# Software-pipeline rework of the DLRM tower: separate dense transpose, three-deep table splitting done in place, re-banked layer PSUM, and a new order of stages and transposes

A Trainium2 kernel in raw Bass, reviewed for correctness before it was run.

## The reference

~~~python
import numpy as np
import jax
import jax.numpy as jnp
def _softmax(x, axis=-1):
    return jax.nn.softmax(x, axis=axis)
def _gelu(x):
    return jax.nn.gelu(x, approximate=True)
def _silu(x):
    return jax.nn.silu(x)
def _sigmoid(x):
    return jax.nn.sigmoid(x)
def _layernorm(x, axis=-1, eps=1e-05):
    m = jnp.mean(x, axis=axis, keepdims=True)
    v = jnp.var(x, axis=axis, keepdims=True)
    return (x - m) / jnp.sqrt(v + eps)
def _scatter_add(tgt, idx, src, axis=0):
    return tgt.at[idx].add(src)
def _segment_sum(src, seg, n):
    return jax.ops.segment_sum(src, seg, n)
kernel_name = 'mk_dlrm_tower_d1_rec_r8_986b79'
def setup_inputs(seed: int=0):
    np.random.seed(seed)
    _w = jnp.asarray
    def _rec_inputs():
        import jax
        import jax.numpy as jnp
        _tk = jax.random.key(seed)
        ids = jnp.stack([jax.random.randint(jax.random.fold_in(_tk, 200 + f), (512,), 0, v, jnp.int32) for f, v in enumerate([1000, 12500, 1000, 1000, 125000, 1000, 12500, 1000, 12500, 12500, 1250, 1250, 1250, 1250, 12500, 1250, 1250, 1000, 12500, 1250, 1000, 1250, 12500, 1250, 1000, 1000])], axis=1)
        tbl_0 = 0.05 * jax.random.normal(jax.random.fold_in(_tk, 500 + 0), (1000, 128), jnp.float32)
        tbl_1 = 0.05 * jax.random.normal(jax.random.fold_in(_tk, 500 + 1), (12500, 128), jnp.float32)
        tbl_2 = 0.05 * jax.random.normal(jax.random.fold_in(_tk, 500 + 2), (1000, 128), jnp.float32)
        tbl_3 = 0.05 * jax.random.normal(jax.random.fold_in(_tk, 500 + 3), (1000, 128), jnp.float32)
        tbl_4 = 0.05 * jax.random.normal(jax.random.fold_in(_tk, 500 + 4), (125000, 128), jnp.float32)
        tbl_5 = 0.05 * jax.random.normal(jax.random.fold_in(_tk, 500 + 5), (1000, 128), jnp.float32)
        tbl_6 = 0.05 * jax.random.normal(jax.random.fold_in(_tk, 500 + 6), (12500, 128), jnp.float32)
        tbl_7 = 0.05 * jax.random.normal(jax.random.fold_in(_tk, 500 + 7), (1000, 128), jnp.float32)
        tbl_8 = 0.05 * jax.random.normal(jax.random.fold_in(_tk, 500 + 8), (12500, 128), jnp.float32)
        tbl_9 = 0.05 * jax.random.normal(jax.random.fold_in(_tk, 500 + 9), (12500, 128), jnp.float32)
        tbl_10 = 0.05 * jax.random.normal(jax.random.fold_in(_tk, 500 + 10), (1250, 128), jnp.float32)
        tbl_11 = 0.05 * jax.random.normal(jax.random.fold_in(_tk, 500 + 11), (1250, 128), jnp.float32)
        tbl_12 = 0.05 * jax.random.normal(jax.random.fold_in(_tk, 500 + 12), (1250, 128), jnp.float32)
        tbl_13 = 0.05 * jax.random.normal(jax.random.fold_in(_tk, 500 + 13), (1250, 128), jnp.float32)
        tbl_14 = 0.05 * jax.random.normal(jax.random.fold_in(_tk, 500 + 14), (12500, 128), jnp.float32)
        tbl_15 = 0.05 * jax.random.normal(jax.random.fold_in(_tk, 500 + 15), (1250, 128), jnp.float32)
        tbl_16 = 0.05 * jax.random.normal(jax.random.fold_in(_tk, 500 + 16), (1250, 128), jnp.float32)
        tbl_17 = 0.05 * jax.random.normal(jax.random.fold_in(_tk, 500 + 17), (1000, 128), jnp.float32)
        tbl_18 = 0.05 * jax.random.normal(jax.random.fold_in(_tk, 500 + 18), (12500, 128), jnp.float32)
        tbl_19 = 0.05 * jax.random.normal(jax.random.fold_in(_tk, 500 + 19), (1250, 128), jnp.float32)
        tbl_20 = 0.05 * jax.random.normal(jax.random.fold_in(_tk, 500 + 20), (1000, 128), jnp.float32)
        tbl_21 = 0.05 * jax.random.normal(jax.random.fold_in(_tk, 500 + 21), (1250, 128), jnp.float32)
        tbl_22 = 0.05 * jax.random.normal(jax.random.fold_in(_tk, 500 + 22), (12500, 128), jnp.float32)
        tbl_23 = 0.05 * jax.random.normal(jax.random.fold_in(_tk, 500 + 23), (1250, 128), jnp.float32)
        tbl_24 = 0.05 * jax.random.normal(jax.random.fold_in(_tk, 500 + 24), (1000, 128), jnp.float32)
        tbl_25 = 0.05 * jax.random.normal(jax.random.fold_in(_tk, 500 + 25), (1000, 128), jnp.float32)
        _rk = jax.random.fold_in(_tk, 7)
        r_dense_features = -0.000520686 + 1.00062 * jax.random.normal(jax.random.fold_in(_rk, 101), (512, 128), jnp.float32)
        W_top1 = 0.0405887 * jax.random.normal(jax.random.fold_in(_tk, 801), (607, 512), jnp.float32)
        W_top2 = 0.0441942 * jax.random.normal(jax.random.fold_in(_tk, 802), (512, 256), jnp.float32)
        W_top3 = 0.0625 * jax.random.normal(jax.random.fold_in(_tk, 803), (256, 1), jnp.float32)
        b_top1 = jnp.zeros((512,), jnp.float32)
        b_top2 = jnp.zeros((256,), jnp.float32)
        return (r_dense_features, ids, tbl_0, tbl_1, tbl_2, tbl_3, tbl_4, tbl_5, tbl_6, tbl_7, tbl_8, tbl_9, tbl_10, tbl_11, tbl_12, tbl_13, tbl_14, tbl_15, tbl_16, tbl_17, tbl_18, tbl_19, tbl_20, tbl_21, tbl_22, tbl_23, tbl_24, tbl_25, W_top1, b_top1, W_top2, b_top2, W_top3)
    r_dense_features, ids, tbl_0, tbl_1, tbl_2, tbl_3, tbl_4, tbl_5, tbl_6, tbl_7, tbl_8, tbl_9, tbl_10, tbl_11, tbl_12, tbl_13, tbl_14, tbl_15, tbl_16, tbl_17, tbl_18, tbl_19, tbl_20, tbl_21, tbl_22, tbl_23, tbl_24, tbl_25, W_top1, b_top1, W_top2, b_top2, W_top3 = _rec_inputs()
    def _L0_rec_setup():
        import jax, jax.numpy as jnp
        import numpy as np
        NUM_SPARSE = 26
        EMBED_DIM = 128
        BATCH = 2048
        key = jax.random.key(seed)
        k1, k2 = jax.random.split(key)
        dense_features = jax.random.normal(k1, (BATCH, EMBED_DIM), dtype=jnp.float32)
        sparse_features = jax.random.normal(k2, (BATCH, NUM_SPARSE, EMBED_DIM), dtype=jnp.float32)
        return {'dense_features': dense_features, 'sparse_features': sparse_features}
    _L0_rec_all = _L0_rec_setup()
    _L0_rec_in = {k: v for k, v in _L0_rec_all.items() if k in ()}
    del _L0_rec_all
    return {'r_dense_features': r_dense_features, 'ids': ids, 'tbl_0': tbl_0, 'tbl_1': tbl_1, 'tbl_2': tbl_2, 'tbl_3': tbl_3, 'tbl_4': tbl_4, 'tbl_5': tbl_5, 'tbl_6': tbl_6, 'tbl_7': tbl_7, 'tbl_8': tbl_8, 'tbl_9': tbl_9, 'tbl_10': tbl_10, 'tbl_11': tbl_11, 'tbl_12': tbl_12, 'tbl_13': tbl_13, 'tbl_14': tbl_14, 'tbl_15': tbl_15, 'tbl_16': tbl_16, 'tbl_17': tbl_17, 'tbl_18': tbl_18, 'tbl_19': tbl_19, 'tbl_20': tbl_20, 'tbl_21': tbl_21, 'tbl_22': tbl_22, 'tbl_23': tbl_23, 'tbl_24': tbl_24, 'tbl_25': tbl_25, 'W_top1': W_top1, 'b_top1': b_top1, 'W_top2': W_top2, 'b_top2': b_top2, 'W_top3': W_top3}
def reference(r_dense_features, ids, tbl_0, tbl_1, tbl_2, tbl_3, tbl_4, tbl_5, tbl_6, tbl_7, tbl_8, tbl_9, tbl_10, tbl_11, tbl_12, tbl_13, tbl_14, tbl_15, tbl_16, tbl_17, tbl_18, tbl_19, tbl_20, tbl_21, tbl_22, tbl_23, tbl_24, tbl_25, W_top1, b_top1, W_top2, b_top2, W_top3):
    import jax
    import jax.numpy as jnp
    def _L0_rec_ref(dense_features, sparse_features):
        import jax, jax.numpy as jnp
        import numpy as np
        NUM_SPARSE = 26
        EMBED_DIM = 128
        BATCH = 2048
        F = NUM_SPARSE + 1
        combined = jnp.concatenate([dense_features[:, None, :], sparse_features], axis=1)
        interactions = jnp.einsum('bfd,bgd->bfg', combined, combined)
        iu, ju = jnp.triu_indices(F, k=1)
        interactions_flat = interactions[:, iu, ju]
        return jnp.concatenate([dense_features, interactions_flat], axis=1)
    e = jnp.stack([tbl_0[ids[:, 0]], tbl_1[ids[:, 1]], tbl_2[ids[:, 2]], tbl_3[ids[:, 3]], tbl_4[ids[:, 4]], tbl_5[ids[:, 5]], tbl_6[ids[:, 6]], tbl_7[ids[:, 7]], tbl_8[ids[:, 8]], tbl_9[ids[:, 9]], tbl_10[ids[:, 10]], tbl_11[ids[:, 11]], tbl_12[ids[:, 12]], tbl_13[ids[:, 13]], tbl_14[ids[:, 14]], tbl_15[ids[:, 15]], tbl_16[ids[:, 16]], tbl_17[ids[:, 17]], tbl_18[ids[:, 18]], tbl_19[ids[:, 19]], tbl_20[ids[:, 20]], tbl_21[ids[:, 21]], tbl_22[ids[:, 22]], tbl_23[ids[:, 23]], tbl_24[ids[:, 24]], tbl_25[ids[:, 25]]], axis=1)
    z = _L0_rec_ref(r_dense_features, e)
    z = z.reshape(z.shape[0], -1)
    h = jnp.concatenate([z, r_dense_features], axis=1)
    h = jnp.maximum(h @ W_top1 + b_top1, 0.0)
    h = jnp.maximum(h @ W_top2 + b_top2, 0.0)
    y = h @ W_top3
    return y
_drawn_inputs = setup_inputs
def setup_inputs(seed=0):
    import zlib
    import numpy as np
    out = dict(_drawn_inputs(seed))
    spreads = {'b_top1': (0.0, 0.1), 'b_top2': (0.0, 0.1)}
    factors = {}
    for name, (base, spread) in spreads.items():
        noise = np.random.default_rng([zlib.crc32(name.encode()), seed]).standard_normal(out[name].shape)
        drawn = base * np.exp(spread * noise) if base else spread * noise
        out[name] = jnp.asarray(drawn.astype(out[name].dtype))
    for name, factor in factors.items():
        out[name] = (out[name] * factor).astype(out[name].dtype)
    return out
~~~

## The kernel before

This version passed the check below.

~~~python
from contextlib import ExitStack
import concourse.bass as bass
from concourse import mybir
F32 = mybir.dt.float32
BF16 = mybir.dt.bfloat16
F16 = mybir.dt.float16
I32 = mybir.dt.int32
U32 = mybir.dt.uint32
ALU = mybir.AluOpType
ACT = mybir.ActivationFunctionType
P = 128
Q = 32
QUADS = P // Q
SLOTS = 32
GROUP = 4
RESIDENT = 6
PARTS = 3
BANKS = 2
BANK = 512
TABLES = 3
CHUNKS = 7
def dlrm_tower(nc, dense, ids, small_ids, small, tables, w1_dense, w1_pairs, w2, vectors, out):
    B, D = dense.shape
    F = len(small) + 1 + len(tables)
    TILES = B // P
    N1, N2 = w1_dense.shape[2], w2.shape[2]
    C1, C2 = N1 // P, N2 // P
    G = QUADS * CHUNKS
    GROUPS = [range(g, min(g + GROUP, F)) for g in range(RESIDENT, F, GROUP)]
    NG = len(GROUPS)
    UNITS = 4
    UQ = Q // UNITS
    LAST = TILES - 1
    V = small[0].shape[0]
    VP = next(p for p in range(P, 0, -1) if V % p == 0)
    VC = V // VP
    assert C1 == 4 and NG - 3 + 1 == C1 and C2 == 2 and D == P and F <= G and UQ * 2 * G <= BANK and NG == 6 and TILES * P == 512 and V <= 2048
    with ExitStack() as ctx:
        def sb(name, shape, dt=F32):
            return ctx.enter_context(nc.sbuf_tensor(name, shape, dt))
        def ps(name, shape):
            return ctx.enter_context(nc.psum_tensor(name, shape, F32))
        def sem(name):
            return ctx.enter_context(nc.semaphore(name))
        ids_sb = sb("ids_sb", [P, TILES, F - 1], I32)
        dense_sb = sb("dense_sb", [P, TILES, D])
        rows = sb("rows", [P, TILES, len(tables), D])
        cols = sb("cols", [P, TILES, P, SLOTS])
        pairs = sb("pairs", [P, 2, CHUNKS, P])
        identity = sb("identity", [P, P])
        table = sb("table", [VP, TABLES, VC, D])
        residue = sb("residue", [VP, VC, D])
        parts = sb("parts", [VP, 2, PARTS, VC, D], BF16)
        onehot = sb("onehot", [VP, 2, VC, TILES * P], BF16)
        ids_wide = sb("ids_wide", [P, 2, TILES * P], I32)
        ids16 = sb("ids16", [P, 2, TILES * P], F16)
        row_index = sb("row_index", [VP, VC], I32)
        row_number = sb("row_number", [VP, VC])
        w1d = sb("w1d", [P, 2, N1])
        w1ds = sb("w1ds", [P, N1])
        w1p = sb("w1p", [P, CHUNKS, N1])
        w2s = sb("w2s", [P, C1, N2])
        vec = sb("vec", [P, C1 + C2 + C2])
        h1 = sb("h1", [P, C1, P])
        h2 = sb("h2", [P, C2, P])
        y = sb("y", [1, B])
        b1, b2, w3 = vec[:, 0:C1], vec[:, C1:C1 + C2], vec[:, C1 + C2:C1 + 2 * C2]
        y_tiles = y[:, :].rearrange("o (q k t) -> o t k q", k=QUADS, t=TILES)
        turned = ps("turned", [P, BANKS, GROUP, P])
        gram = ps("gram", [P, 2, BANK])
        layer_ps = ps("layer_ps", [P, 2, 4 * P])
        found_ps = [gram[:, j, :] for j in range(2)]
        h1_ps = [layer_ps[:, n // 2, n % 2 * P:(n % 2 + 1) * P] for n in range(C1)]
        h2_ps = [layer_ps[:, m, 2 * P:3 * P] for m in range(C2)]
        y_ps = layer_ps[0:1, 0, 3 * P:4 * P]
        ids_landed = sem("ids_landed")
        dense_landed = sem("dense_landed")
        table_landed = [sem(f"table_landed{j}") for j in range(RESIDENT)]
        row_index_ready = sem("row_index_ready")
        row_number_ready = sem("row_number_ready")
        wide_landed = [sem(f"wide_landed{j}") for j in range(RESIDENT)]
        ids16_ready = sem("ids16_ready")
        onehot_ready = sem("onehot_ready")
        high_ready = sem("high_ready")
        residue_ready = sem("residue_ready")
        middle_ready = sem("middle_ready")
        low_ready = sem("low_ready")
        found = sem("found")
        found_copied = sem("found_copied")
        gathered = [[sem(f"gathered{t}_{k}") for k in range(NG)] for t in range(TILES)]
        w1d_landed = sem("w1d_landed")
        w1p_landed = sem("w1p_landed")
        w2_landed = sem("w2_landed")
        vec_landed = sem("vec_landed")
        identity_zeroed = sem("identity_zeroed")
        identity_ready = sem("identity_ready")
        cols_zeroed = sem("cols_zeroed")
        w1d_summed = sem("w1d_summed")
        group_turned = [sem(f"group_turned{b}") for b in range(BANKS)]
        group_copied = [sem(f"group_copied{b}") for b in range(BANKS)]
        unit_done = sem("unit_done")
        unit_moved = [sem(f"unit_moved_{e}") for e in ("act", "dve")]
        h1_done = [sem(f"h1_done_{e}") for e in ("act", "dve")]
        h1_relued = [sem(f"h1_relued_{e}") for e in ("act", "dve")]
        h2_done = [sem(f"h2_done_{e}") for e in ("act", "dve")]
        h2_relued = [sem(f"h2_relued_{e}") for e in ("act", "dve")]
        y_done = sem("y_done")
        y_copied = sem("y_copied")
        y_stored = sem("y_stored")
        def bank(t, k):
            return (t * NG + k) % BANKS
        def uses(t, k, b):
            return (t * NG + k + BANKS - 1 - b) // BANKS
        def beside_lookup(j):
            k = 2 * (j - (RESIDENT - NG // 2))
            return range(k, k + 2) if k >= 0 else range(0)
        def beside_stage(k):
            return {NG - 2: range(0), NG - 1: range(0), NG: range(NG - 2, NG)}.get(k, range(k, k + 1))
        block = ctx.enter_context(nc.Block())
        @block.sync
        def _(sp):
            sp.dma_start(ids_sb[:], ids.rearrange("(p t) f -> p t f", t=TILES)).then_inc(ids_landed, 16)
            for j in range(RESIDENT):
                if j >= 2:
                    sp.wait_ge(ids16_ready, j - 1)
                sp.dma_start(ids_wide[:, j % 2], small_ids[j:j + 1, :].to_broadcast([P, TILES * P])).then_inc(wide_landed[j], 16)
                if j >= TABLES:
                    sp.wait_ge(residue_ready, j - TABLES + 1)
                rows_of = small[j].rearrange("(p c) d -> p c d", c=VC)
                for p0, p1 in ((0, VP // 16 * 16), (VP // 16 * 16, VP)):
                    sp.dma_start(table[p0:p1, j % TABLES], rows_of[p0:p1]).then_inc(table_landed[j], 16)
            sp.dma_start(dense_sb[:], dense.rearrange("(p t) d -> p t d", t=TILES)).then_inc(dense_landed, 16)
            sp.wait_ge(found, 1)
            sp.dma_start(w1d[:], w1_dense).then_inc(w1d_landed, 16)
            sp.dma_start(vec[:], vectors).then_inc(vec_landed, 16)
            sp.dma_start(w1p[:], w1_pairs).then_inc(w1p_landed, 16)
            sp.dma_start(w2s[:], w2).then_inc(w2_landed, 16)
            sp.wait_ge(y_copied, TILES)
            sp.dma_start(out.rearrange("b o -> o b"), y[:]).then_inc(y_stored, 16)
            sp.wait_ge(y_stored, 16)
        @block.gpsimd
        def _(pool):
            pool.memset(identity[:], 0.0).then_inc(identity_zeroed, 1)
            pool.wait_ge(identity_zeroed, 1)
            pool.affine_select(out=identity[:], in_=identity[:], compare_op=ALU.not_equal, fill=1.0, base=0,
                               pattern=[[-1, P]], channel_multiplier=1).then_inc(identity_ready, 1)
            pool.iota(row_index[:], pattern=[[1, VC]], base=0, channel_multiplier=VC).then_inc(row_index_ready, 1)
            pool.wait_ge(ids_landed, 16)
            for t in range(TILES):
                for k in range(NG):
                    for f in GROUPS[k]:
                        n = f - RESIDENT - 1
                        if n >= 0:
                            pool.indirect_dma_start(
                                rows[:, t, n, :], None, tables[n], bass.IndirectOffsetOnAxis(
                                    ap=ids_sb[:, t, f - 1:f].bitcast(U32), axis=0)
                            ).then_inc(gathered[t][k], 16)
        @block.tensor
        def _(pe):
            def transposes(t, k):
                b = bank(t, k)
                if t == 0 and k == 0:
                    pe.wait_ge(dense_landed, 16)
                pe.wait_ge(gathered[t][k], 16 * (len(GROUPS[k]) - (k == 0)))
                if uses(t, k, b) > 0:
                    pe.wait_ge(group_copied[b], uses(t, k, b))
                for n, f in enumerate(GROUPS[k]):
                    row = dense_sb[:, t, :] if f == RESIDENT else rows[:, t, f - RESIDENT - 1, :]
                    last = pe.transpose(turned[:, b, n, :], row, identity[:])
                last.then_inc(group_turned[b], 1)
            def look_up(j):
                if j >= 2:
                    pe.wait_ge(found_copied, j - 1)
                for part, ready in enumerate((high_ready, middle_ready, low_ready)):
                    pe.wait_ge(ready, j + 1)
                    for c in range(VC):
                        if part == 0:
                            pe.wait_ge(onehot_ready, VC * j + c + 1)
                        last = pe.matmul(found_ps[j % 2], parts[:, j % 2, part, c, :], onehot[:, j % 2, c, :],
                                         start=(part == 0 and c == 0), stop=(part == PARTS - 1 and c == VC - 1))
                last.then_inc(found, 1)
            def wait_for_cols(t, groups):
                for b in range(BANKS):
                    pe.wait_ge(group_copied[b], uses(t, groups, b))
            def gram_units(t, u0, u1):
                for u in range(u0, u1):
                    if UNITS * t + u >= 2:
                        for moved in unit_moved:
                            pe.wait_ge(moved, UNITS * t + u - 1)
                    for q in range(u * UQ, (u + 1) * UQ):
                        at = q % UQ * 2 * G
                        for k in (0, 2):
                            two = cols[:, t, QUADS * q + k:QUADS * q + k + 2, :]
                            last = pe.matmul(gram[Q * k:Q * (k + 2), u % 2, at:at + 2 * G], two.rearrange("d k f -> d (k f)"),
                                             two[:, :, 0:G], start=True, stop=True)
                    last.then_inc(unit_done, 1)
            def layer1(n, weights, rhs, start=False, stop=False):
                return pe.matmul(h1_ps[n], weights[:, n * P:(n + 1) * P], rhs,
                                 start=start and n % 2 == 0, stop=stop, skip_group_check=True)
            def layer1_dense(t):
                pe.wait_ge(w1d_summed, 1)
                if t > 0:
                    pe.wait_ge(y_copied, t)
                for n in range(C1):
                    layer1(n, w1ds, cols[:, t, :, RESIDENT].rearrange("d (q k) -> d k q", k=QUADS), start=True)
            def layer1_pairs(t, n):
                pe.wait_ge(w1p_landed, 16)
                for c in range(CHUNKS):
                    last = layer1(n, w1p[:, c, :], pairs[:, t % 2, c, :], stop=(c == CHUNKS - 1))
                if n % 2 == 1:
                    last.then_inc(h1_done[n // 2], 1)
            def layer2(t):
                pe.wait_ge(w2_landed, 16)
                for m in range(C2):
                    for n in range(C1):
                        if m == 0 and n % 2 == 0:
                            pe.wait_ge(h1_relued[n // 2], t + 1)
                        last = pe.matmul(h2_ps[m], w2s[:, n, m * P:(m + 1) * P], h1[:, n, :],
                                         start=(n == 0), stop=(n == C1 - 1))
                    last.then_inc(h2_done[m], 1)
            def layer3(t):
                pe.wait_ge(vec_landed, 16)
                for m in range(C2):
                    pe.wait_ge(h2_relued[m], t + 1)
                    last = pe.matmul(y_ps, w3[:, m:m + 1], h2[:, m, :], start=(m == 0), stop=(m == C2 - 1))
                last.then_inc(y_done, 1)
            def stage(s, k):
                if k == 0:
                    if s == 0:
                        pe.wait_ge(cols_zeroed, 1)
                        pe.wait_ge(found_copied, RESIDENT)
                    if s > 0:
                        layer2(s - 1)
                    wait_for_cols(s, NG)
                    gram_units(s, 0, 1)
                    if s > 0:
                        layer3(s - 1)
                    gram_units(s, 1, 2)
                if k == 1:
                    gram_units(s, 2, 4)
                if k == 2:
                    layer1_dense(s)
                if k == 3:
                    for moved in unit_moved:
                        pe.wait_ge(moved, UNITS * (s + 1))
                if k >= 3:
                    layer1_pairs(s, k - 3)
            pe.wait_ge(identity_ready, 1)
            for j in range(RESIDENT):
                for k in beside_lookup(j):
                    transposes(0, k)
                look_up(j)
            for s in range(TILES):
                for k in range(NG + 1):
                    stage(s, k)
                    if s + 1 < TILES:
                        for g in beside_stage(k):
                            transposes(s + 1, g)
            layer2(TILES - 1)
            layer3(TILES - 1)
        def copy_group(eng, copy, t, k):
            b = bank(t, k)
            eng.wait_ge(group_turned[b], uses(t, k, b) + 1)
            f0, n = GROUPS[k][0], len(GROUPS[k])
            copy(cols[:, t, :, f0:f0 + n].rearrange("d b f -> d f b"),
                 turned[:, b, 0:n, :]).then_inc(group_copied[b], 1)
        def move_units(eng, copy, t, e, u0, u1):
            for u in range(u0, u1):
                eng.wait_ge(unit_done, UNITS * t + u + 1)
                unit = gram[:, u % 2, 0:UQ * 2 * G].rearrange("f (q n) -> f q n", n=2 * G)
                for quad in (2 * e, 2 * e + 1):
                    for j in range(QUADS):
                        g = quad % 2 * G + CHUNKS * j
                        last = copy(pairs[Q * j:Q * (j + 1), t % 2, :, Q * quad + u * UQ:Q * quad + (u + 1) * UQ],
                                    unit[Q * quad:Q * (quad + 1), :, g:g + CHUNKS].rearrange("f q c -> f c q"))
                last.then_inc(unit_moved[e], 1)
        @block.scalar
        def _(act):
            def relu_h1(t):
                act.wait_ge(vec_landed, 16)
                act.wait_ge(h1_done[0], t + 1)
                for n in range(2):
                    last = act.activation(h1[:, n, :], h1_ps[n], ACT.Relu, bias=b1[:, n:n + 1])
                last.then_inc(h1_relued[0], 1)
            def relu_h2(t):
                act.wait_ge(h2_done[0], t + 1)
                act.activation(h2[:, 0, :], h2_ps[0], ACT.Relu, bias=b2[:, 0:1]).then_inc(h2_relued[0], 1)
            def convert_ids(j):
                act.wait_ge(wide_landed[j], 16)
                if j >= 2:
                    act.wait_ge(onehot_ready, VC * (j - 1))
                act.copy(ids16[:, j % 2, :], ids_wide[:, j % 2, :]).then_inc(ids16_ready, 1)
            def split_table(j):
                act.wait_ge(table_landed[j], 32)
                if j >= 2:
                    act.wait_ge(found, j - 1)
                act.copy(parts[:, j % 2, 0], table[:, j % TABLES]).then_inc(high_ready, 1)
                act.wait_ge(residue_ready, j + 1)
                act.copy(parts[:, j % 2, 1], residue[:]).then_inc(middle_ready, 1)
            def copy_found(j):
                act.wait_ge(found, j + 1)
                act.copy(cols[:, :, :, j].rearrange("d t b -> d (t b)"), found_ps[j % 2]).then_inc(found_copied, 1)
            def stage(s, k):
                if k == 0:
                    if s > 0:
                        relu_h2(s - 1)
                    move_units(act, act.copy, s, 0, 0, 2)
                if k == 1:
                    move_units(act, act.copy, s, 0, 2, 4)
                if k == 4:
                    relu_h1(s)
            convert_ids(0)
            split_table(0)
            convert_ids(1)
            for j in range(RESIDENT):
                for k in beside_lookup(j):
                    if bank(0, k) == 0:
                        copy_group(act, act.copy, 0, k)
                if j + 1 < RESIDENT:
                    split_table(j + 1)
                copy_found(j)
                if j + 2 < RESIDENT:
                    convert_ids(j + 2)
            for s in range(TILES):
                for k in range(NG + 1):
                    stage(s, k)
                    for g in beside_stage(k):
                        if s + 1 < TILES and bank(s + 1, g) == 0:
                            copy_group(act, act.copy, s + 1, g)
            relu_h2(TILES - 1)
        @block.vector
        def _(dve):
            def relu_h1(t):
                dve.wait_ge(vec_landed, 16)
                dve.wait_ge(h1_done[1], t + 1)
                for n in range(2, C1):
                    last = dve.tensor_scalar(h1[:, n, :], h1_ps[n], b1[:, n:n + 1], 0.0, ALU.add, ALU.max)
                last.then_inc(h1_relued[1], 1)
            def relu_h2(t):
                dve.wait_ge(h2_done[1], t + 1)
                dve.tensor_scalar(h2[:, 1, :], h2_ps[1], b2[:, 1:2], 0.0, ALU.add, ALU.max).then_inc(h2_relued[1], 1)
            def copy_y(t):
                dve.wait_ge(y_done, t + 1)
                dve.tensor_copy(y_tiles[:, t, :, :],
                                y_ps.rearrange("o (k q) -> o k q", k=QUADS)).then_inc(y_copied, 1)
            def one_hot(j):
                dve.wait_ge(ids16_ready, j + 1)
                if j >= 2:
                    dve.wait_ge(found, j - 1)
                for c in range(VC):
                    dve.tensor_scalar(onehot[:, j % 2, c, :], ids16[0:VP, j % 2, :], row_number[:, c:c + 1],
                                      None, ALU.is_equal).then_inc(onehot_ready, 1)
            def prepare(j):
                if j == 0:
                    one_hot(j)
                else:
                    dve.wait_ge(low_ready, j)
                dve.wait_ge(high_ready, j + 1)
                dve.tensor_tensor(residue[:], table[:, j % TABLES], parts[:, j % 2, 0], ALU.subtract).then_inc(residue_ready, 1)
                if j > 0:
                    one_hot(j)
                dve.wait_ge(middle_ready, j + 1)
                dve.tensor_tensor(parts[:, j % 2, 2], residue[:], parts[:, j % 2, 1],
                                  ALU.subtract).then_inc(low_ready, 1)
            def stage(s, k):
                if k == 0:
                    if s > 0:
                        relu_h2(s - 1)
                    move_units(dve, dve.tensor_copy, s, 1, 0, 1)
                    if s > 0:
                        copy_y(s - 1)
                    move_units(dve, dve.tensor_copy, s, 1, 1, 2)
                if k == 1:
                    move_units(dve, dve.tensor_copy, s, 1, 2, 4)
                if k == 6:
                    relu_h1(s)
            dve.memset(cols[:, 0, :, F:SLOTS], 0.0)
            dve.memset(cols[:, 1, :, F:SLOTS], 0.0)
            dve.wait_ge(row_index_ready, 1)
            dve.tensor_copy(row_number[:], row_index[:]).then_inc(row_number_ready, 1)
            dve.wait_ge(row_number_ready, 1)
            prepare(0)
            for j in range(RESIDENT):
                for k in beside_lookup(j):
                    if bank(0, k) == 1:
                        copy_group(dve, dve.tensor_copy, 0, k)
                if j + 1 < RESIDENT:
                    prepare(j + 1)
            for t in range(2, TILES):
                last = dve.memset(cols[:, t, :, F:SLOTS], 0.0)
            last.then_inc(cols_zeroed, 1)
            dve.wait_ge(w1d_landed, 16)
            dve.tensor_tensor(w1ds[:], w1d[:, 0, :], w1d[:, 1, :], ALU.add).then_inc(w1d_summed, 1)
            for s in range(TILES):
                for k in range(NG + 1):
                    stage(s, k)
                    for g in beside_stage(k):
                        if s + 1 < TILES and bank(s + 1, g) == 1:
                            copy_group(dve, dve.tensor_copy, s + 1, g)
            relu_h2(TILES - 1)
            copy_y(TILES - 1)
def kernel(**inputs):
    import numpy as np
    import concourse.bacc as bacc
    from concourse.bass_utils import run_bass_kernel_spmd
    a = {k: np.ascontiguousarray(v) for k, v in inputs.items()}
    dense, ids = a["r_dense_features"], a["ids"]
    tables = [a[f"tbl_{n}"] for n in range(ids.shape[1])]
    w1, w2, w3 = a["W_top1"], a["W_top2"], a["W_top3"]
    D, F, N1 = dense.shape[1], len(tables) + 1, w1.shape[1]
    small_rows = min(len(t) for t in tables)
    small = [n for n, t in enumerate(tables) if len(t) == small_rows][:RESIDENT]
    order = small + [n for n in range(len(tables)) if n not in small]
    slot = {n: s + (s >= len(small)) for s, n in enumerate(order)}
    slot_of = [len(small)] + [slot[n] for n in range(len(tables))]
    w1_dense = np.ascontiguousarray(np.stack([w1[:D], w1[-D:]], axis=1))
    w1_pairs = np.zeros((P, CHUNKS, N1), w1.dtype)
    row = D
    for f in range(F):
        for g in range(f + 1, F):
            first, second = sorted((slot_of[f], slot_of[g]))
            w1_pairs[SLOTS * (second // CHUNKS) + first, second % CHUNKS] = w1[row]
            row += 1
    arrays = {
        "dense": dense, "ids": ids[:, order],
        "small_ids": ids[:, small].reshape(P, -1, len(small)).transpose(2, 1, 0).reshape(len(small), -1),
        **{f"table{s}": tables[n] for s, n in enumerate(order)},
        "w1_dense": w1_dense, "w1_pairs": w1_pairs,
        "w2": np.ascontiguousarray(w2.reshape(N1 // P, P, -1).transpose(1, 0, 2)),
        "vectors": np.concatenate([v.reshape(-1, P).T for v in (a["b_top1"], a["b_top2"], w3)], axis=1),
    }
    nc = bacc.Bacc("TRN2", target_bir_lowering=False, num_devices=1)
    ap = {k: nc.dram_tensor(k, v.shape, mybir.dt.from_np(v.dtype), kind="ExternalInput").ap()
          for k, v in arrays.items()}
    out = nc.dram_tensor("out", (dense.shape[0], 1), F32, kind="ExternalOutput").ap()
    dlrm_tower(nc, ap["dense"], ap["ids"], ap["small_ids"], [ap[f"table{s}"] for s in range(len(small))],
               [ap[f"table{s}"] for s in range(len(small), len(order))],
               ap["w1_dense"], ap["w1_pairs"], ap["w2"], ap["vectors"], out)
    arrays = {k: np.ascontiguousarray(v) for k, v in arrays.items()}
    return run_bass_kernel_spmd(nc, [arrays], core_ids=[0]).results[0]["out"]
~~~

## The change

The change takes the dense feature out of the gathered groups and transposes all four tiles of it in one bank early on, so the gathered features form five full groups of four. The bf16 splitting of the resident tables now keeps three slots and leaves its residue in the table buffer, so ScalarE can run further ahead of the lookups. Layer 2 and layer 3 outputs get PSUM banks of their own, so layer 2 can be split over stages and layer 1 of the next tile no longer waits for y. The first group of tile 1 is transposed before the main loop to fill the PE.

~~~diff
--- before.py
+++ after.py
@@ -25,17 +25,17 @@
     TILES = B // P
     N1, N2 = w1_dense.shape[2], w2.shape[2]
     C1, C2 = N1 // P, N2 // P
     G = QUADS * CHUNKS
-    GROUPS = [range(g, min(g + GROUP, F)) for g in range(RESIDENT, F, GROUP)]
+    GROUPS = [range(g, min(g + GROUP, F)) for g in range(RESIDENT + 1, F, GROUP)]
     NG = len(GROUPS)
     UNITS = 4
     UQ = Q // UNITS
     LAST = TILES - 1
     V = small[0].shape[0]
     VP = next(p for p in range(P, 0, -1) if V % p == 0)
     VC = V // VP
-    assert C1 == 4 and NG - 3 + 1 == C1 and C2 == 2 and D == P and F <= G and UQ * 2 * G <= BANK and NG == 6 and TILES * P == 512 and V <= 2048
+    assert C1 == 4 and C2 == 2 and D == P and F <= G and UQ * 2 * G <= BANK and TILES == GROUP and TILES * P == 512 and V <= 2048
     with ExitStack() as ctx:
         def sb(name, shape, dt=F32):
             return ctx.enter_context(nc.sbuf_tensor(name, shape, dt))
         def ps(name, shape):
@@ -48,10 +48,9 @@
         cols = sb("cols", [P, TILES, P, SLOTS])
         pairs = sb("pairs", [P, 2, CHUNKS, P])
         identity = sb("identity", [P, P])
         table = sb("table", [VP, TABLES, VC, D])
-        residue = sb("residue", [VP, VC, D])
-        parts = sb("parts", [VP, 2, PARTS, VC, D], BF16)
+        parts = sb("parts", [VP, TABLES, PARTS, VC, D], BF16)
         onehot = sb("onehot", [VP, 2, VC, TILES * P], BF16)
         ids_wide = sb("ids_wide", [P, 2, TILES * P], I32)
         ids16 = sb("ids16", [P, 2, TILES * P], F16)
         row_index = sb("row_index", [VP, VC], I32)
@@ -67,13 +66,13 @@
         b1, b2, w3 = vec[:, 0:C1], vec[:, C1:C1 + C2], vec[:, C1 + C2:C1 + 2 * C2]
         y_tiles = y[:, :].rearrange("o (q k t) -> o t k q", k=QUADS, t=TILES)
         turned = ps("turned", [P, BANKS, GROUP, P])
         gram = ps("gram", [P, 2, BANK])
-        layer_ps = ps("layer_ps", [P, 2, 4 * P])
+        layer_ps = ps("layer_ps", [P, 4, BANK])
         found_ps = [gram[:, j, :] for j in range(2)]
         h1_ps = [layer_ps[:, n // 2, n % 2 * P:(n % 2 + 1) * P] for n in range(C1)]
-        h2_ps = [layer_ps[:, m, 2 * P:3 * P] for m in range(C2)]
-        y_ps = layer_ps[0:1, 0, 3 * P:4 * P]
+        h2_ps = [layer_ps[:, 2 + m, 0:P] for m in range(C2)]
+        y_ps = layer_ps[0:1, 2, P:2 * P]
         ids_landed = sem("ids_landed")
         dense_landed = sem("dense_landed")
         table_landed = [sem(f"table_landed{j}") for j in range(RESIDENT)]
         row_index_ready = sem("row_index_ready")
@@ -107,16 +106,18 @@
         y_done = sem("y_done")
         y_copied = sem("y_copied")
         y_stored = sem("y_stored")
         def bank(t, k):
-            return (t * NG + k) % BANKS
+            return (1 + t * NG + k) % BANKS
         def uses(t, k, b):
-            return (t * NG + k + BANKS - 1 - b) // BANKS
+            return (1 + t * NG + k + BANKS - 1 - b) // BANKS
         def beside_lookup(j):
-            k = 2 * (j - (RESIDENT - NG // 2))
-            return range(k, k + 2) if k >= 0 else range(0)
-        def beside_stage(k):
-            return {NG - 2: range(0), NG - 1: range(0), NG: range(NG - 2, NG)}.get(k, range(k, k + 1))
+            k = j - (RESIDENT - NG + 1)
+            return range(NG - 2, NG) if j == RESIDENT - 1 else range(k, k + 1) if k >= 0 else range(0)
+        def beside_stage(s, k):
+            if s == LAST or (s, k) == (0, 0):
+                return range(0)
+            return {0: [0], 1: [1], 3: [2], 5: [3], 6: range(4, NG)}.get(k, range(0))
         block = ctx.enter_context(nc.Block())
         @block.sync
         def _(sp):
             sp.dma_start(ids_sb[:], ids.rearrange("(p t) f -> p t f", t=TILES)).then_inc(ids_landed, 16)
@@ -124,13 +125,14 @@
                 if j >= 2:
                     sp.wait_ge(ids16_ready, j - 1)
                 sp.dma_start(ids_wide[:, j % 2], small_ids[j:j + 1, :].to_broadcast([P, TILES * P])).then_inc(wide_landed[j], 16)
                 if j >= TABLES:
-                    sp.wait_ge(residue_ready, j - TABLES + 1)
+                    sp.wait_ge(low_ready, j - TABLES + 1)
                 rows_of = small[j].rearrange("(p c) d -> p c d", c=VC)
                 for p0, p1 in ((0, VP // 16 * 16), (VP // 16 * 16, VP)):
                     sp.dma_start(table[p0:p1, j % TABLES], rows_of[p0:p1]).then_inc(table_landed[j], 16)
-            sp.dma_start(dense_sb[:], dense.rearrange("(p t) d -> p t d", t=TILES)).then_inc(dense_landed, 16)
+                if j == 1:
+                    sp.dma_start(dense_sb[:], dense.rearrange("(p t) d -> p t d", t=TILES)).then_inc(dense_landed, 16)
             sp.wait_ge(found, 1)
             sp.dma_start(w1d[:], w1_dense).then_inc(w1d_landed, 16)
             sp.dma_start(vec[:], vectors).then_inc(vec_landed, 16)
             sp.dma_start(w1p[:], w1_pairs).then_inc(w1p_landed, 16)
@@ -149,25 +151,26 @@
             for t in range(TILES):
                 for k in range(NG):
                     for f in GROUPS[k]:
                         n = f - RESIDENT - 1
-                        if n >= 0:
-                            pool.indirect_dma_start(
-                                rows[:, t, n, :], None, tables[n], bass.IndirectOffsetOnAxis(
-                                    ap=ids_sb[:, t, f - 1:f].bitcast(U32), axis=0)
-                            ).then_inc(gathered[t][k], 16)
+                        pool.indirect_dma_start(
+                            rows[:, t, n, :], None, tables[n], bass.IndirectOffsetOnAxis(
+                                ap=ids_sb[:, t, f - 1:f].bitcast(U32), axis=0)
+                        ).then_inc(gathered[t][k], 16)
         @block.tensor
         def _(pe):
+            def transpose_dense():
+                pe.wait_ge(dense_landed, 16)
+                for t in range(TILES):
+                    last = pe.transpose(turned[:, 0, t, :], dense_sb[:, t, :], identity[:])
+                last.then_inc(group_turned[0], 1)
             def transposes(t, k):
                 b = bank(t, k)
-                if t == 0 and k == 0:
-                    pe.wait_ge(dense_landed, 16)
-                pe.wait_ge(gathered[t][k], 16 * (len(GROUPS[k]) - (k == 0)))
+                pe.wait_ge(gathered[t][k], 16 * len(GROUPS[k]))
                 if uses(t, k, b) > 0:
                     pe.wait_ge(group_copied[b], uses(t, k, b))
                 for n, f in enumerate(GROUPS[k]):
-                    row = dense_sb[:, t, :] if f == RESIDENT else rows[:, t, f - RESIDENT - 1, :]
-                    last = pe.transpose(turned[:, b, n, :], row, identity[:])
+                    last = pe.transpose(turned[:, b, n, :], rows[:, t, f - RESIDENT - 1, :], identity[:])
                 last.then_inc(group_turned[b], 1)
             def look_up(j):
                 if j >= 2:
                     pe.wait_ge(found_copied, j - 1)
@@ -175,9 +178,9 @@
                     pe.wait_ge(ready, j + 1)
                     for c in range(VC):
                         if part == 0:
                             pe.wait_ge(onehot_ready, VC * j + c + 1)
-                        last = pe.matmul(found_ps[j % 2], parts[:, j % 2, part, c, :], onehot[:, j % 2, c, :],
+                        last = pe.matmul(found_ps[j % 2], parts[:, j % TABLES, part, c, :], onehot[:, j % 2, c, :],
                                          start=(part == 0 and c == 0), stop=(part == PARTS - 1 and c == VC - 1))
                 last.then_inc(found, 1)
             def wait_for_cols(t, groups):
                 for b in range(BANKS):
@@ -198,27 +201,28 @@
                 return pe.matmul(h1_ps[n], weights[:, n * P:(n + 1) * P], rhs,
                                  start=start and n % 2 == 0, stop=stop, skip_group_check=True)
             def layer1_dense(t):
                 pe.wait_ge(w1d_summed, 1)
-                if t > 0:
-                    pe.wait_ge(y_copied, t)
                 for n in range(C1):
                     layer1(n, w1ds, cols[:, t, :, RESIDENT].rearrange("d (q k) -> d k q", k=QUADS), start=True)
             def layer1_pairs(t, n):
                 pe.wait_ge(w1p_landed, 16)
                 for c in range(CHUNKS):
                     last = layer1(n, w1p[:, c, :], pairs[:, t % 2, c, :], stop=(c == CHUNKS - 1))
                 if n % 2 == 1:
                     last.then_inc(h1_done[n // 2], 1)
-            def layer2(t):
+            def layer2(t, ms, ns):
                 pe.wait_ge(w2_landed, 16)
-                for m in range(C2):
-                    for n in range(C1):
-                        if m == 0 and n % 2 == 0:
+                if t > 0:
+                    pe.wait_ge(y_copied, t)
+                for m in ms:
+                    for n in ns:
+                        if n % 2 == 0:
                             pe.wait_ge(h1_relued[n // 2], t + 1)
                         last = pe.matmul(h2_ps[m], w2s[:, n, m * P:(m + 1) * P], h1[:, n, :],
                                          start=(n == 0), stop=(n == C1 - 1))
-                    last.then_inc(h2_done[m], 1)
+                    if n == C1 - 1:
+                        last.then_inc(h2_done[m], 1)
             def layer3(t):
                 pe.wait_ge(vec_landed, 16)
                 for m in range(C2):
                     pe.wait_ge(h2_relued[m], t + 1)
@@ -229,36 +233,43 @@
                     if s == 0:
                         pe.wait_ge(cols_zeroed, 1)
                         pe.wait_ge(found_copied, RESIDENT)
                     if s > 0:
-                        layer2(s - 1)
+                        layer2(s - 1, [0], range(C1))
                     wait_for_cols(s, NG)
-                    gram_units(s, 0, 1)
-                    if s > 0:
-                        layer3(s - 1)
-                    gram_units(s, 1, 2)
+                    gram_units(s, 0, 2)
                 if k == 1:
                     gram_units(s, 2, 4)
                 if k == 2:
+                    if s > 0:
+                        layer2(s - 1, [1], range(C1))
                     layer1_dense(s)
+                    if s > 0:
+                        layer3(s - 1)
                 if k == 3:
                     for moved in unit_moved:
                         pe.wait_ge(moved, UNITS * (s + 1))
                 if k >= 3:
                     layer1_pairs(s, k - 3)
             pe.wait_ge(identity_ready, 1)
             for j in range(RESIDENT):
+                if j == 1:
+                    transpose_dense()
                 for k in beside_lookup(j):
                     transposes(0, k)
                 look_up(j)
+            transposes(1, 0)
             for s in range(TILES):
-                for k in range(NG + 1):
+                for k in range(7):
                     stage(s, k)
-                    if s + 1 < TILES:
-                        for g in beside_stage(k):
-                            transposes(s + 1, g)
-            layer2(TILES - 1)
-            layer3(TILES - 1)
+                    for g in beside_stage(s, k):
+                        transposes(s + 1, g)
+            layer2(LAST, range(C2), range(2))
+            layer2(LAST, range(C2), range(2, C1))
+            layer3(LAST)
+        def copy_dense(eng, copy):
+            eng.wait_ge(group_turned[0], 1)
+            copy(cols[:, :, :, RESIDENT], turned[:, 0, :, :]).then_inc(group_copied[0], 1)
         def copy_group(eng, copy, t, k):
             b = bank(t, k)
             eng.wait_ge(group_turned[b], uses(t, k, b) + 1)
             f0, n = GROUPS[k][0], len(GROUPS[k])
@@ -289,15 +300,16 @@
                 act.wait_ge(wide_landed[j], 16)
                 if j >= 2:
                     act.wait_ge(onehot_ready, VC * (j - 1))
                 act.copy(ids16[:, j % 2, :], ids_wide[:, j % 2, :]).then_inc(ids16_ready, 1)
-            def split_table(j):
+            def high(j):
                 act.wait_ge(table_landed[j], 32)
-                if j >= 2:
-                    act.wait_ge(found, j - 1)
-                act.copy(parts[:, j % 2, 0], table[:, j % TABLES]).then_inc(high_ready, 1)
+                if j >= TABLES:
+                    act.wait_ge(found, j - TABLES + 1)
+                act.copy(parts[:, j % TABLES, 0], table[:, j % TABLES]).then_inc(high_ready, 1)
+            def middle(j):
                 act.wait_ge(residue_ready, j + 1)
-                act.copy(parts[:, j % 2, 1], residue[:]).then_inc(middle_ready, 1)
+                act.copy(parts[:, j % TABLES, 1], table[:, j % TABLES]).then_inc(middle_ready, 1)
             def copy_found(j):
                 act.wait_ge(found, j + 1)
                 act.copy(cols[:, :, :, j].rearrange("d t b -> d (t b)"), found_ps[j % 2]).then_inc(found_copied, 1)
             def stage(s, k):
@@ -309,26 +321,35 @@
                     move_units(act, act.copy, s, 0, 2, 4)
                 if k == 4:
                     relu_h1(s)
             convert_ids(0)
-            split_table(0)
+            high(0)
             convert_ids(1)
+            middle(0)
+            high(1)
             for j in range(RESIDENT):
+                if j > 0:
+                    copy_found(j - 1)
+                if j == 1:
+                    copy_dense(act, act.copy)
                 for k in beside_lookup(j):
                     if bank(0, k) == 0:
                         copy_group(act, act.copy, 0, k)
-                if j + 1 < RESIDENT:
-                    split_table(j + 1)
-                copy_found(j)
                 if j + 2 < RESIDENT:
                     convert_ids(j + 2)
+                    high(j + 2)
+                if j + 1 < RESIDENT:
+                    middle(j + 1)
+            copy_found(RESIDENT - 1)
+            if bank(1, 0) == 0:
+                copy_group(act, act.copy, 1, 0)
             for s in range(TILES):
-                for k in range(NG + 1):
+                for k in range(7):
                     stage(s, k)
-                    for g in beside_stage(k):
-                        if s + 1 < TILES and bank(s + 1, g) == 0:
+                    for g in beside_stage(s, k):
+                        if bank(s + 1, g) == 0:
                             copy_group(act, act.copy, s + 1, g)
-            relu_h2(TILES - 1)
+            relu_h2(LAST)
         @block.vector
         def _(dve):
             def relu_h1(t):
                 dve.wait_ge(vec_landed, 16)
@@ -349,57 +370,57 @@
                     dve.wait_ge(found, j - 1)
                 for c in range(VC):
                     dve.tensor_scalar(onehot[:, j % 2, c, :], ids16[0:VP, j % 2, :], row_number[:, c:c + 1],
                                       None, ALU.is_equal).then_inc(onehot_ready, 1)
-            def prepare(j):
-                if j == 0:
-                    one_hot(j)
-                else:
-                    dve.wait_ge(low_ready, j)
+            def residue(j):
                 dve.wait_ge(high_ready, j + 1)
-                dve.tensor_tensor(residue[:], table[:, j % TABLES], parts[:, j % 2, 0], ALU.subtract).then_inc(residue_ready, 1)
-                if j > 0:
-                    one_hot(j)
+                dve.tensor_tensor(table[:, j % TABLES], table[:, j % TABLES], parts[:, j % TABLES, 0],
+                                  ALU.subtract).then_inc(residue_ready, 1)
+            def low(j):
                 dve.wait_ge(middle_ready, j + 1)
-                dve.tensor_tensor(parts[:, j % 2, 2], residue[:], parts[:, j % 2, 1],
+                dve.tensor_tensor(parts[:, j % TABLES, 2], table[:, j % TABLES], parts[:, j % TABLES, 1],
                                   ALU.subtract).then_inc(low_ready, 1)
             def stage(s, k):
                 if k == 0:
-                    if s > 0:
-                        relu_h2(s - 1)
-                    move_units(dve, dve.tensor_copy, s, 1, 0, 1)
-                    if s > 0:
-                        copy_y(s - 1)
-                    move_units(dve, dve.tensor_copy, s, 1, 1, 2)
+                    move_units(dve, dve.tensor_copy, s, 1, 0, 2)
                 if k == 1:
                     move_units(dve, dve.tensor_copy, s, 1, 2, 4)
+                if k == 2 and s > 0:
+                    relu_h2(s - 1)
+                    copy_y(s - 1)
                 if k == 6:
                     relu_h1(s)
             dve.memset(cols[:, 0, :, F:SLOTS], 0.0)
             dve.memset(cols[:, 1, :, F:SLOTS], 0.0)
             dve.wait_ge(row_index_ready, 1)
             dve.tensor_copy(row_number[:], row_index[:]).then_inc(row_number_ready, 1)
             dve.wait_ge(row_number_ready, 1)
-            prepare(0)
+            one_hot(0)
+            residue(0)
+            low(0)
             for j in range(RESIDENT):
                 for k in beside_lookup(j):
                     if bank(0, k) == 1:
                         copy_group(dve, dve.tensor_copy, 0, k)
                 if j + 1 < RESIDENT:
-                    prepare(j + 1)
+                    residue(j + 1)
+                    one_hot(j + 1)
+                    low(j + 1)
+            if bank(1, 0) == 1:
+                copy_group(dve, dve.tensor_copy, 1, 0)
             for t in range(2, TILES):
                 last = dve.memset(cols[:, t, :, F:SLOTS], 0.0)
             last.then_inc(cols_zeroed, 1)
             dve.wait_ge(w1d_landed, 16)
             dve.tensor_tensor(w1ds[:], w1d[:, 0, :], w1d[:, 1, :], ALU.add).then_inc(w1d_summed, 1)
             for s in range(TILES):
-                for k in range(NG + 1):
+                for k in range(7):
                     stage(s, k)
-                    for g in beside_stage(k):
-                        if s + 1 < TILES and bank(s + 1, g) == 1:
+                    for g in beside_stage(s, k):
+                        if bank(s + 1, g) == 1:
                             copy_group(dve, dve.tensor_copy, s + 1, g)
-            relu_h2(TILES - 1)
-            copy_y(TILES - 1)
+            relu_h2(LAST)
+            copy_y(LAST)
 def kernel(**inputs):
     import numpy as np
     import concourse.bacc as bacc
     from concourse.bass_utils import run_bass_kernel_spmd
~~~

## The check

The check is the build for the chip, then a run in the instruction-level simulator with its race detector on. The run must end, and the outputs must be finite and agree with the reference within bounds. The ways it can end:

A. it passes
B. a data race: two accesses to the same memory (SBUF, PSUM or DRAM) that nothing orders, a PSUM bank conflict among them
C. a semaphore race: a wait that different increments can meet, or an increment or clear that is not ordered with a wait and can change what the wait sees
D. deadlock or hang: instructions wait on each other for ever, whether the build finds the cycle, the simulator stops, or the run times out
E. NaN or inf turns up in an output or on the way
F. wrong values: finite, but they differ from the reference by more than the check allows
G. a read of memory that was never written or still holds another tile's data, or an access out of bounds
H. the build refuses the kernel: no space, an operand or instruction that the hardware rules do not allow, or a check of the builder such as low-precision accumulation
I. the chip stops the program with an error

## The review, before the run

Sizes first. F = 27, so `GROUPS` starts at 7 and gives five groups of four (NG = 5). V = 1000 gives VP = 125, VC = 8. `parts` grows by 6144 B and `residue` frees 4096 B. The SBUF total is about 199,680 B per partition, under the roughly 208 KiB usable. PSUM is `turned` 2 banks, `gram` 2 and `layer_ps` 4: exactly eight.

**Turned banks.** Dense is index 0 and group (t,k) is index 1+5t+k. `uses` counts the earlier indices of the same parity: ceil(i/2) for bank 0, floor(i/2) for bank 1.
- ScalarE copies indices 0, 2, 4, 6, 8, … and VectorE copies 1, 3, 5, 7, …, each in rising order, so every `group_copied[b]` has one incrementer.
- Index 2 waits for one copy (dense). Index 6, `transposes(1, 0)`, waits for three.
- `wait_for_cols(0, NG)` asks for 3 and 3. For s = 1 it asks for 6 and 5. Both match the copies issued.
- `beside_lookup` yields 0, 1, 2, then 3–4 for j = 2..5. `beside_stage` yields groups 1–4 for s = 0, 0–4 for s = 1 and 2, and none for the last tile. No group is missed or repeated.

**In-place table.** This is the riskiest buffer. `high(j)` reads the table, `residue(j)` overwrites it after `high_ready`, `middle(j)` reads after `residue_ready`, and `low(j)` reads after `middle_ready`. The same-engine read after write on VectorE, residue to low, is closed through ScalarE's semaphore. The refill waits `low_ready >= j - TABLES + 1`, which is exactly `low(j-3)`, and every earlier reader is ordered before it.

**Parts slots.** `high(j)` waits `found >= j-2`, so `look_up(j-3)` is finished. `low(j)` follows `one_hot(j)`, which already waited for `found >= j-1`. `onehot`, `ids16` and `ids_wide` keep depth two with their old waits.

**Lookup prologue deadlock.** Traced for j = 0..5.
- ScalarE at j = 1 needs found 1, the dense transpose, `one_hot(1)`, low 1 and residue 3. All precede it without depending on it.
- ScalarE at j = 3 needs `transposes(0,1)`, which PE issues before `look_up(3)`. `high(5)` needs low 3, and that needs only `middle(2)` from j = 1.
- No cycle was found.

**Layer PSUM.** This deserves the least trust, since the old `y_copied` wait left `layer1_dense`.
- y now shares bank 2 with `h2_ps[0]`, not bank 0. `layer3` waits `h2_relued[0]` before its start clears bank 2. The next `layer2` waits `y_copied >= t` before writing bank 2.
- `h2_ps[1]` is alone in bank 3. Its reader finished before `layer3` of the previous tile completed.
- Banks 0 and 1 are rewritten by `layer1_dense(s)` only after `layer2(s-1,[0],…)` waited for both `h1_relued`.
- The last-tile split of layer 2 leaves two groups open, in banks 2 and 3, with no start in between. Each `h2_done` still gets one increment per tile.

**h1 and h2 reuse.** `layer2(s-1,[1])` at stage 2 still reads h1. `relu_h1(s)` waits for `h1_done`, raised by later PE work, and PE completes matmuls in order, as the Trainium skill's TensorE page says. h2 is protected the same way.

**Main-loop deadlock.** VectorE moves units 0–3 before `relu_h2(s-1)` and `copy_y(s-1)` at stage 2. PE needs the moves of units 0 and 1 for its gram units and only then issues `layer2(…,[1])` and `layer3`. ScalarE's `relu_h2` needs only `layer2(…,[0])`, issued first in stage 0. The final `y_copied >= 3` is met at stage (3,2).

**Other.** The dense copy maps `turned[:,0,t,b]` to `cols[:,t,b,6]`, with shapes agreeing. Unused slots are zeroed before `cols_zeroed`. `gathered` waits for 64 from four DMAs. The split arithmetic is unchanged. No stale reference to the removed `residue` tensor remains.

Chances: A 90%, B 3%, C 1%, D 2%, E 0.5%, F 1.5%, G 0.5%, H 1%, I 0.5%.

Forecast: A.

## The result

The version passed the check.

## Why

The run shows the version ended, raced nowhere the detector looked, and matched the reference. The explanations below come from the code. No version with one of these lines altered is shown, so every slip named here is not run.

**Layer PSUM.** In stage 2, PE issues `layer1_dense(s)`, then `layer3(s - 1)`, and `layer1_pairs` from stage 3 on. Layer 1's accumulation in banks 0 and 1 is therefore open while layer 3 starts its own.
- `y_ps = layer_ps[0:1, 2, P:2 * P]` puts that start in bank 2. With the old `y_ps` in bank 0, the start would have cleared the written-bits of bank 0 on partitions 0–31. By the Trainium skill's PSUM page, the pair matmuls would then overwrite the dense part there.
- The removed `y_copied` wait had to go. `layer1_dense(s)` stands before `layer3(s - 1)` in PE's stream. Had it still waited for `y_copied` to reach s, it would have waited for a copy that needs the later `layer3(s - 1)`: a hang.
- The wait moved to `layer2`. Tile t > 0 waits `pe.wait_ge(y_copied, t)`, so VectorE has read y before PE writes bank 2 again.
- Banks 0 and 1 are free for `layer1_dense(s)`, because `layer2(s - 1, [0], range(C1))` in stage 0 waited for both `h1_relued` semaphores.

**Table slots.** `residue(j)` overwrites the table, and `middle(j)` and `low(j)` read it afterwards. The refill waits `sp.wait_ge(low_ready, j - TABLES + 1)`, so `low(j-3)`, the last reader, is done. The old `residue_ready` wait in that place would have let the DMA land under those two readers.

**Parts slots.** `act.wait_ge(found, j - TABLES + 1)` means `look_up(j-3)` has finished before slot `j % TABLES` is rewritten. That lookup itself waited for `low(j-3)`, so VectorE's reads of the slot are over too. Leaving `j % 2` in `look_up` would have read the wrong slot from j = 2 on.

**Turned banks.** Dense is index 0 and group (t, k) is index 1 + 5t + k. The leading 1 in `bank` and `uses` counts the dense transpose. `transposes(0, 1)` is index 2 and waits for one copy of bank 0, which `copy_dense` supplies. Without the 1 in both, group (0, 0) would have taken bank 0 with no wait, while `copy_dense` might still be reading it. ScalarE does all bank 0 copies and VectorE all bank 1 copies, in rising order. `wait_for_cols` asks for 3 and 3 at s = 0, then 6 and 5 at s = 1: the copies of dense and of every group through tile s. At s = 0 bank 0's fourth use, `transposes(1, 0)`, has been issued too, and the wait rightly leaves its copy out.

**Transposes per stage.** `transposes(1, 0)` runs before the loop, and `(s, k) == (0, 0)` returns an empty range. The stage lists give groups 1–4 for s = 0 and 0–4 for s = 1 and 2. PE, ScalarE and VectorE all use the same function, so they agree on the groups of each stage, and by this count no group is handled twice or skipped.

The result does not settle how near the error came to the bound, nor whether the new order is faster.

## On a chip

No run on a chip is shown, so timing and real overlap are open. ScalarE and VectorE can read the same `gram` bank at the same moment, but `for quad in (2 * e, 2 * e + 1)` keeps them in different quadrants, which the Trainium skill's PSUM page reports as measured clean. The other cross-engine orders rest on the semaphore waits in the code, and on each engine finishing its instructions in order where one increment covers several of them.

## The review in hindsight

The forecast was right. The deciding step was the re-derivation of each moved wait: `low_ready` for the table refill, `found >= j-2` for the parts slots, and the `uses` counts with the dense transpose as index 0. It also followed the `y_copied` wait from `layer1_dense` to `layer2`.

One sentence holds on one reading only. The review says the last-tile split of layer 2 leaves two groups open "with no start in between". In code order, `layer2(LAST, range(C2), range(2))` starts m = 0 in bank 2 and then m = 1 in bank 3, before m = 0 gets its second half. No start falls while both groups are open, but the start of m = 1 falls inside the open group of m = 0; it is harmless because it is in another bank.

The layer PSUM item names y's new bank but does not say why it is needed: `layer3(s - 1)` starts while layer 1's group of tile s is open. That was the strongest ground for closing the item.

## What to carry to other kernels

When a wait is moved or dropped, list every reader and writer of the buffer or PSUM bank it guarded, and find the line that now orders each pair. When matmul groups are reordered, look for any `start` issued while another group is open in the same bank and quadrant, since it clears that group's written-bits. When a buffer is updated in place, its refill must be ordered after every reader of the old and of the updated contents, on every engine that reads it. When a new first user of a rotating bank is added, recount the index behind every wait from zero.
